# A change to a kernel

A Trainium2 kernel in raw Bass. Each change is traced through the code before it is run; then its result is given, and at the end why.

## The inputs

From the reference program:

~~~python
kernel_name = 'mk_seq_postln_d2_jaxref_r4_7f2bab'
~~~

The reference program's inputs, by name, type and shape:

~~~text
L0_attn_x: float32 [4, 1024, 256]
L0_attn_w_qkv: float32 [768, 256]
L0_attn_w_out: float32 [256, 256]
L0_ffn_W_r: float32 [256, 256]
L0_ffn_W_k: float32 [256, 256]
L0_ffn_W_v: float32 [256, 256]
L0_ffn_mu_r: float32 [256]
L0_ffn_mu_k: float32 [256]
L1_attn_Wq: float32 [256, 256]
L1_attn_bq: float32 [256]
L1_attn_Wk: float32 [256, 256]
L1_attn_bk: float32 [256]
L1_attn_Wv: float32 [256, 256]
L1_attn_bv: float32 [256]
L1_attn_Wo: float32 [256, 256]
L1_attn_bo: float32 [256]
L1_attn_random_features: float32 [16, 64]
L1_ffn_ln1_g: float32 [256]
L1_ffn_ln1_b: float32 [256]
L1_ffn_Wqkv: float32 [256, 768]
L1_ffn_Wproj: float32 [256, 256]
L1_ffn_ln2_g: float32 [256]
L1_ffn_ln2_b: float32 [256]
L1_ffn_Wgate: float32 [256, 8]
L1_ffn_W1: float32 [8, 256, 1024]
L1_ffn_b1: float32 [8, 1024]
L1_ffn_W2: float32 [8, 1024, 256]
L1_ffn_b2: float32 [8, 256]
~~~

## The kernel

This version passes the check below. Parts that the changes do not touch are left out, as marked.

~~~python
from collections import namedtuple
from contextlib import ExitStack
import numpy as np
import concourse.bass as bass
from concourse import mybir
ALU = mybir.AluOpType
ACT = mybir.ActivationFunctionType
AX = mybir.AxisListType
F32 = mybir.dt.float32
BF16 = mybir.dt.bfloat16
U32 = mybir.dt.uint32
P = 128
B, T, D = 4, 1024, 256
NT = T // P
NC = D // P
H, HD = 16, 16
HG = 4
NG = H // HG
WINDOW = 64
HALF = HD // 2
SCALE = HD ** -0.5
# ... lines 22 to 28 stand in the diff
N = B * T
CAP = 2 * N // E_
NF = F_ // P
# ... lines 32 to 34 left out
BANK = 512
DROPPED = 65536.0
def named(things):
    return namedtuple("Named", list(things))(*things.values())
# ... lines 39 to 49 left out
def dve_chain(dve, sem):
# ... lines 51 to 53 left out
        ins.then_inc(sem, 1)
        dve.wait_ge(sem, count[0])
# ... lines 56 to 62 stand in the diff
        mine = self.kinds.setdefault(x[0], [])
        self.steps[x] = Step(engine, cost, [y for y in after if y is not None] + mine[-1:])
        mine.append(x)
    def arrange(self):
        steps = self.steps
        order = {x: n for k in self.kinds.values() for n, x in enumerate(k)}
        followers = {x: [] for x in steps}
        for x, st in steps.items():
            for y in st.after:
                followers[y].append(x)
        waiting = {x: len(followers[x]) for x in steps}
        urgent, ends = {}, [x for x in steps if not followers[x]]
        while ends:
            x = ends.pop()
            st = steps[x]
# ... lines 78 to 83 left out
        for kind, xs in self.kinds.items():
            queues.setdefault(steps[xs[0]].engine, []).append([list(reversed(xs))])
        free_at, done, banks, bank_free = {}, {}, {}, {b: 0.0 for b in self.BANKS}
        self.program = {e: [] for e in ("PE", "DVE", "ACT", "POOL", "SP")}
        self.bank, self.after, used = {}, {}, {}
        issue_of = {(r,) + x[1:]: x for k, r in self.TAKEN_BY.items() for x in self.kinds.get(k, [])}
        now, left = 0.0, len(steps)
        while left:
            soonest, moved = None, False
            for engine, lists in queues.items():
                at = free_at.get(engine, 0.0)
                best = None
                for (q,) in lists:
                    if not q:
                        continue
# ... lines 99 to 105 stand in the diff
                        ready = max(ready, bank_free[b])
                    start = max(at, ready)
                    if start > now:
                        soonest = start if soonest is None else min(soonest, start)
                    elif best is None or urgent[x] > urgent[best[0]]:
                        best = (x, q)
                if best is not None:
# ... lines 113 to 116 left out
                    end = now + steps[x].cost
                    free_at[engine] = done[x] = end
                    self.program[engine].append(x)
# ... lines 120 to 129 left out
        self.order = order
# ... lines 131 to 145 left out
class Plan(Planner):
# ... lines 147 to 154 left out
        self.windowed, self.fetched = windowed, fetched
        self.groups = len(windowed)
# ... lines 157 to 168 left out
    def place_of(self, g):
        return self.of_kind[self.windowed[g]].index(g)
# ... lines 171 to 190 left out
    def describe(self):
        groups, windowed, add = self.groups, self.windowed, self.add
# ... lines 193 to 196 left out
        def name(kind, *at):
            x = (kind,) + at
            return x if x in self.steps else None
# ... lines 200 to 202 left out
        if fetched:
            add(("source",), "SP", 6.0)
            for y in range(2):
                for c in range(NC):
                    add(("fetch", y, c), "PE", 0.45, ("source",))
                    add(("refill", y, c), "ACT", 0.6, ("fetch", y, c))
        def prep(j):
            for t in range(NT):
                n = NT * j + t
# ... lines 212 to 218 stand in the diff
                    q = t // 2
                    m = 4 * j + q
                    add(("high", j, q), "ACT", 0.62, ("turn", j, t), *[name("load", g, a, 5, None if g else 1)
                                                                      for g in (2 * j - 2, 2 * j - 1) if j for a in range(2)])
                    add(("rest", j, q), "DVE", 0.7, ("high", j, q), name("low", *divmod(m - 2, 4)) if m >= 2 else None)
                    add(("mid", j, q), "ACT", 0.55, ("rest", j, q))
                    add(("low", j, q), "POOL", 1.2, ("mid", j, q))
                if j == 0 and t % 4 == 3:
                    load(0, t // 4)
            for g in (2 * j, 2 * j + 1):
                if g:
                    load(g)
        def load(g, y=None):
            last = ("power",) + self.last_piece(g - RING, 1) if g >= RING else None
            q = 3 if y is None else 2 * y + 1
# ... lines 234 to 237 left out
        def unit(g, h):
# ... lines 239 to 253 left out
            add(("spread", g, h), "SP", 0.5, ("lines", g, h))
        def softmax(g, h):
            mine = (g, h)
            cells = self.query_cells(g, h)
            for t, a, e in cells:
                i = self.cells.index((g, h, t))
                for x in self.pieces(g, a, e):
                    n, w = len(x[0]), e - a
                    add(("exp", g, h, t, x), "PE", 0.03 + n * (w + (w if windowed[g] else 0)) * 0.00042, ("spread", g, h))
                    add(("power", g, h, t, x), "ACT", 0.18 + n * w * 0.00085, ("exp", g, h, t, x),
                        name("values", *self.cells[i - CELLS]) if i >= CELLS else None)
                clear = self.diagonal((g, h, t))
                if clear:
                    add(("clear", g, h, t), "POOL", 0.75, ("power", g, h, t, x))
                add(("values", g, h, t), "PE", 0.1 + (e - a) * 0.0017, ("clear", g, h, t) if clear else ("power", g, h, t, x),
# ... lines 269 to 275 stand in the diff
                add(("keep", g - 1, h), "ACT", 0.6, ("back", g - 1, h))
        prep(0)
        prep(1)
        for n in range(groups + 1):
            for h in range(2):
                if n < groups:
# ... lines 282 to 289 stand in the diff
            self.add((name + "_root", h), "ACT", 0.5, (name + "_var", h))
            self.add((name + "_scale", h), "DVE", 1.1, (name + "_root", h))
            for out in applied:
                for t in range(4 * h, 4 * h + 2):
                    read = (("x3_act", t), ("x3_dve", t + 2)) if out == "h" else (("x4", 2 * h + 1),) * 2 if out == "z" else ((), ())
                    self.add((out + "_act", t), "ACT", 0.58, (name + "_scale", h), read[0] or None)
                    self.add((out + "_dve", t + 2), "DVE", 0.41, (name + "_scale", h), read[1] or None)
    def describe_route(self):
        add = self.add
        add(("x3_in",), "SP", 3.0)
# ... lines 300 to 324 left out
    def describe_layer(self):
        add = self.add
# ... lines 327 to 365 left out
            add(("residual", h), "POOL", 2.4, ("x2_turn", h, 1))
        for h in range(2):
# ... lines 368 to 374 stand in the diff
        for h in range(2):
            for c in range(NC):
# ... lines 377 to 381 left out
        add(("kv",), "PE", 3.5, ("k_feat", 3), ("v1_sum", 3), *routed)
# ... lines 383 to 386 left out
        add(("a_take",), "ACT", 0.6, ("a",))
        for k in range(4):
# ... lines 389 to 397 stand in the diff
                add(("h_turn", h, c), "PE", 0.45, ("proj", self.of_kind[False][-1] // 2, NT - 1) if self.of_kind[False] else None, ("h_act", 4 * h + 1), ("h_dve", 4 * h + 3))
                add(("h_take", h, c), "ACT", 0.78, ("h_turn", h, c),
                    ("proj", self.of_kind[False][-1] // 2, NT - 1) if self.of_kind[False] else None)
    def diagonal(self, cell):
        g, h, t = cell
        return not self.windowed[g] and P * t >= BANK * h
# ... lines 404 to 406 left out
    def wait_bank(self, pe, x, s):
        y = self.after[x]
        if y is not None and y[0] not in LAYER_KINDS:
            pe.wait_ge({"proj": s.pj_read, "fetch": s.fetched, "max": s.max_read, "rows": s.rows_read, "exp": s.exp_done,
                        "out": s.out_read, "back": s.back_read}[y[0]], self.order[y] + 1)
        elif y is not None:
            self.done(pe, s, self.TAKEN_BY[y[0]], *y[1:])
    def done(self, eng, s, *x):
        eng.wait_ge(s._asdict()[SIGNAL.get(x[0], x[0])], self.order[x] + 1)
SLOTS_OF = (((0, 1, 2), (3, 4), (5,)), ((0, 3, 5), (1, 4), (2,)))
def attend_and_pass_on(nc, u, s, windowed, ahead=None, next_x=None, route=None, later=None, slots_gathered=None, slots_dram=None, z_dram=None,
                       x4_dram=None):
    plan = Plan(windowed, next_x is not None, route is not None)
    groups, order = plan.groups, plan.order
# ... lines 421 to 438 left out
    def load_done(eng, g, y=None):
        if g:
            eng.wait_ge(loaded[g], 16 * 2 * SLOTS)
        else:
            for n in range(2) if y is None else (y,):
                eng.wait_ge(loaded[groups + n], 16 * 2 * SLOTS)
# ... lines 445 to 450 left out
    def half(h):
        return slice(BANK * h, BANK * h + BANK)
    def four(h):
        return slice(4 * h, 4 * h + 4)
    def product(pe, out, lhs, rhs, k):
        for t in range(2):
            for c in range(NC):
                ins = pe.matmul(out[:, D * t:D * t + D], lhs[:, c, P * (2 * k + t):P * (2 * k + t + 1)], rhs[:, c, :],
# ... lines 459 to 464 left out
    def by_features(pe, out, weights, x, h, c):
        for a in range(NC):
            ins = pe.matmul(out, weights[:, a, P * c:P * c + P], x[:, a, half(h)], start=(a == 0), stop=(a == NC - 1))
        return ins
    norm_of = {"z": 1, "n1": 0, "n2": 0, "n3": 0}
# ... lines 470 to 476 stand in the diff
        return 2 if name == "n3" else 1
    sem = s._asdict()
    xa = u.xa[:, :, 1:T + 1]
    with nc.Block() as block:
        @block.sync
        def _(sp):
            for x in plan.program["SP"]:
                kind = x[0]
                if kind == "source":
                    sp.dma_start(u.src[:, :, :], next_x.rearrange("o (t p) d -> p (o t) d", p=P)).then_inc(s.src_in, 16)
                elif kind == "load":
                    _, g, a, slot, y = x
                    part = [slot in slots for slots in SLOTS_OF[a]].index(True)
                    sp.wait_ge((s.high_done, s.mid_done, s.low_done)[part], 4 * (g // 2) + (4 if y is None else 2 * y + 2))
                    if g >= RING:
                        sp.wait_ge(s.exp_done, order[("power",) + plan.last_piece(g - RING, 1)] + 1)
                    cols = slice(0, T) if y is None else slice(BANK * y, BANK * y + BANK)
                    sp.dma_start(u.qk[g % RING][HD * slot:HD * slot + HD, HG * a:HG * a + HG, cols],
                                 u.split[HG * HD * (g % 2):HG * HD * (g % 2 + 1), a, part, cols]
                                 ).then_inc(loaded[g if g else groups + y], 16)
                elif kind == "spread":
                    _, g, h = x
                    n = unit_number(g, h)
                    sp.wait_ge(s.rows_read, n + 1)
# ... lines 501 to 507 stand in the diff
                    done(sp, "x3_dve", 7)
                    sp.dma_start(x4_dram[bass.ds(ahead * T, T), :].rearrange("(t p) d -> p t d", p=P), u.x3[:, :, :]
# ... lines 510 to 516 stand in the diff
                    done(sp, "z_dve", 7)
                    sp.dma_start(z_dram[bass.ds(route * T, T), :].rearrange("(t p) d -> p t d", p=P), u.y[:, :, :]
                                 ).then_inc(s.z_out, 16)
            for n in range(2):
                if groups:
                    sp.wait_ge(rows_sent[n], 16 * groups)
            if ahead is not None:
                sp.wait_ge(s.x3_out, 16)
            if route is not None:
                sp.wait_ge(s.x4_out, 16)
                sp.wait_ge(s.z_out, 16)
        @block.tensor
        def _(pe):
            for x in plan.program["PE"]:
                kind = x[0]
                if x in plan.bank:
                    plan.wait_bank(pe, x, s)
                if kind in LAYER_KINDS:
# ... lines 535 to 558 left out
                    elif kind == "o_turn":
                        pe.wait_ge(s.out_read, order[("divide", plan.of_kind[True][-1], x[1])] + 1)
                        ins = turned(pe, out, u.o, x[1], 1)
                    elif kind == "pj":
                        done(pe, "o_take", x[1] // 2)
                        pe.wait_ge(s.back_read, order[("keep", plan.of_kind[True][0], x[1] // 2)] + 1)
# ... lines 565 to 642 left out
                elif kind == "turn":
                    t = x[2]
                    pe.wait_ge(s.added, n + 1)
# ... lines 646 to 671 left out
                elif kind == "exp":
# ... lines 673 to 675 left out
                    if windowed[g]:
                        pe.matmul(out, u.id16[:, :], u.mask_k[:, :, a - P * t:e - P * t], start=True, stop=True,
                                  skip_group_check=True)
                    for i, h in enumerate(heads):
                        ins = pe.matmul(out[:, i, :], q[0:KM, HG + h, P * t:P * t + P], q[0:KM, h, a:e],
                                        start=not windowed[g], stop=True, skip_group_check=True)
                    ins.then_inc(s.exp_ready, 1)
                elif kind == "values":
                    h2, t = x[2:]
                    t0 = plan.query_cells(g, h2)[0][0]
                    a, e = [c[1:] for c in plan.query_cells(g, h2) if c[0] == t][0]
                    if plan.diagonal(x[1:]):
                        pe.wait_ge(s.cleared, order[("clear", g, h2, t)] + 1)
                    else:
                        pe.wait_ge(s.exp_done, order[("power", g, h2, t, plan.pieces(g, a, e)[-1])] + 1)
# ... lines 691 to 697 stand in the diff
                elif kind == "out":
                    h2 = x[2]
                    pe.wait_ge(s.o_read, n + 1)
                    for t in range(4):
                        ins = pe.transpose(u.psum[:, plan.bank[x], P * t:P * t + P],
                                           u.ot_sb[:, BANK * h2 + P * t:BANK * h2 + P * t + P], u.id32[:, :])
                    ins.then_inc(s.out_ready, 1)
                elif kind == "back":
                    y = x[2]
                    pe.wait_ge(s.out_read, order[("divide", g + 1, y)] + 1)
                    for t in range(4):
                        ins = pe.transpose(u.psum[:, plan.bank[x], P * t:P * t + P], o_of(g)[:, 4 * y + t, 0:P], u.id32[:, :])
                    ins.then_inc(s.back_ready, 1)
        @block.scalar
        def _(act):
# ... lines 713 to 719 left out
            for x in plan.program["ACT"]:
                kind = x[0]
                if kind in LAYER_KINDS:
# ... lines 723 to 732 left out
                    elif kind == "x2_take":
                        done(act, "mix_r", 1)
                        ins = take(x, "x2_turn", xa[:, x[2], half(x[1])])
                    elif kind == "h_take":
                        if projected[False]:
                            act.wait_ge(s.pj_ready, projected[False])
                        ins = take(x, "h_turn", u.xt[:, x[2], half(x[1])], u.ln1g, u.ln1b)
                    elif kind.endswith("_root"):
                        name, h = norm_step(x)
                        w, n = u.norms[norm_of[name]], both(name)
                        done(act, name + "_var", h)
                        link(act.activation(w.lnv[:, 0:n, four(h)], w.var[:, 0:n, four(h)], ACT.Ln))
                        ins = act.activation(w.root[:, 0:n, four(h)], w.lnv[:, 0:n, four(h)], ACT.Exp, scale=-0.5)
                    elif kind.endswith("_act"):
                        out, t = norm_step(x)
                        name, n = which[out]
                        w = u.norms[norm_of[name]]
# ... lines 750 to 757 stand in the diff
                        done(act, "top")
                        ins = act.activation(u.gexp[:, :, :], u.gexp[:, :, :], ACT.Exp)
# ... lines 760 to 762 left out
                    elif kind == "r_abs":
                        done(act, "r", x[1])
                        ins = act.activation(pair(u.o, x[1]), bank_of("r", x[1]), ACT.Abs)
                    elif kind == "r_exp":
                        done(act, "r_abs", x[1])
                        ins = act.activation(pair(u.o, x[1]), pair(u.o, x[1]), ACT.Exp, scale=-1.0)
                    elif kind == "r_ln":
                        done(act, "r_exp", x[1])
                        ins = act.activation(pair(u.o, x[1]), pair(u.o, x[1]), ACT.Ln, bias=u.one[:, :])
                    elif kind == "r_gate":
                        done(act, "r_low", x[1])
                        ins = act.activation(pair(u.o, x[1]), pair(u.o, x[1]), ACT.Exp)
                    elif kind == "k1_exp":
                        k = x[1]
# ... lines 777 to 783 stand in the diff
                            done(act, *product_read)
                        ins = act.activation(xa[:, c, half(h)], bank_of("q1", h, c), ACT.Exp, bias=u.bq[:, c:c + 1])
                    elif kind == "m_take":
                        done(act, "m")
                        ins = act.activation(u.mt[:, :, :].rearrange("p c x -> p (c x)"), bank_of("m")[:, 0:D], ACT.Copy)
# ... lines 789 to 794 left out
                n = order[x]
                if kind == "power":
# ... lines 797 to 800 left out
                    if i >= CELLS and heads[0] == 0:
                        act.wait_ge(s.pv_done, i - CELLS + 1)
# ... lines 803 to 814 left out
                elif kind == "lines":
# ... lines 816 to 818 left out
                    act.activation(u.mrow[n % 2][0:3 * HG, :], rows_bank(("rows",) + x[1:]), ACT.Copy).then_inc(s.rows_read, 1)
                elif kind == "collect":
                    h2 = x[2]
                    act.wait_ge(s.pv_done, order[("values", g, h2, plan.query_cells(g, h2)[-1][0])] + 1)
                    if g:
                        act.wait_ge(s.out_ready, order[("out", g - 1, h2)] + 1)
# ... lines 825 to 838 left out
        def _(dve):
            link = dve_chain(dve, s.chain)
            def parts_of_maxima(n, g, h):
                dve.wait_ge(s.max_read, order[("reduce", g, 4 * h + 3,
# ... lines 843 to 856 left out
            def sum_and_stats(x, product_kind, base, out, w):
                k = x[1]
                done(dve, product_kind, k)
                chained(dve.tensor_tensor(pair(out, k), bank_of(product_kind, k), pair(base, k), ALU.add))
                for t in (2 * k, 2 * k + 1):
                    ins = dve.bn_stats(w.bn[:, t, :], out[:, t, :])
                return ins
            for x in plan.program["DVE"]:
                kind = x[0]
# ... lines 866 to 872 stand in the diff
                        done(dve, "residual", x[1] // 2)
                        ins = sum_and_stats(x, "out1", u.src, u.src, u.norms[0])
                    elif kind == "stats2":
                        k = x[1]
                        done(dve, "y2", k)
                        for t in (2 * k, 2 * k + 1):
                            ins = dve.bn_stats(u.norms[0].bn[:, t, :], u.src[:, t, :])
                    elif kind.endswith("_var"):
                        name, h = norm_step(x)
                        w = u.norms[norm_of[name]]
# ... lines 883 to 889 left out
                    elif kind.endswith("_scale"):
                        name, h = norm_step(x)
                        w, n = u.norms[norm_of[name]], both(name)
# ... lines 893 to 901 left out
                    elif kind.endswith("_dve"):
                        out, t = norm_step(x)
                        name, n = which[out]
                        w = u.norms[norm_of[name]]
# ... lines 906 to 913 stand in the diff
                        h = x[1]
                        done(dve, "x1_take", h, 1)
                        if h:
                            done(dve, "r", 1)
                        elif route is not None:
                            done(dve, "logits")
                        ins = dve.tensor_tensor(u.dx[:, :, :], xa[:, :, half(h)], u.xa[:, :, half(h)], ALU.subtract)
                    elif kind == "mix_k":
# ... lines 922 to 925 left out
                        for c in range(NC):
                            ins = dve.scalar_tensor_tensor(u.xk[:, c, :], u.dx[:, c, :], u.muk[:, c:c + 1], u.xa[:, c, half(h)],
# ... lines 928 to 934 left out
                    elif kind == "r_low":
                        k = x[1]
                        done(dve, "r_ln", k)
                        ins = dve.scalar_tensor_tensor(pair(u.o, k), bank_of("r", k), 0.0, pair(u.o, k), ALU.min, ALU.subtract)
                    elif kind == "gated":
# ... lines 940 to 942 left out
                        ins = dve.tensor_tensor(pair(u.o, k), bank_of("v0", k), pair(u.o, k), ALU.mult)
                    elif kind == "k1_sum":
# ... lines 945 to 948 left out
                        ins = dve.tensor_tensor(u.kfeat[:, half(k)].rearrange("p (t d) -> p t d", t=2), bank_pair("k1", k),
                                                u.bk[:, :].unsqueeze(1).broadcast_to([P, 2, D]), ALU.add)
# ... lines 951 to 957 stand in the diff
                        done(dve, "v1", k)
                        ins = dve.tensor_tensor(u.o[:, 2 * k:2 * k + 2, :], bank_pair("v1", k),
                                                u.bv[:, :].unsqueeze(1).broadcast_to([P, 2, D]), ALU.add)
                    elif kind == "q_feat":
                        _, h, c = x
                        done(dve, "q_low", h, c)
                        ins = dve.scalar_tensor_tensor(xa[:, c, half(h)], bank_of("q1", h, c), u.bq_plus[:, c:c + 1],
                                                       xa[:, c, half(h)], ALU.add, ALU.max)
                    elif kind == "kv_mask":
                        done(dve, "kv")
                        ins = dve.tensor_tensor(u.kvm[:, :, :], bank_of("kv")[:, 0:D].rearrange("p (c x) -> p c x", c=NC),
# ... lines 969 to 997 left out
                    elif kind == "place":
# ... lines 999 to 1010 left out
                        dve.wait_ge(slots_gathered, 16 * TOPK * NT * (route + 1))
# ... lines 1012 to 1016 left out
                        dve.tensor_scalar(u.next_token[:, :], u.next_token[:, :], float(T), None, ALU.add)
# ... lines 1018 to 1022 left out
                n = order[x]
                if kind == "rotate":
                    t = x[2]
                    r = u.psum[:, plan.bank[("proj", g, t)], :]
                    dve.wait_ge(s.pj_ready, n + 1)
                    if n >= 2:
                        dve.wait_ge(s.added, n - 1)
                    dve.tensor_tensor(u.product[n % 2][:, :, :, :],
# ... lines 1031 to 1039 stand in the diff
                    dve.wait_ge(s.high_done, n + 1)
                    if n >= 2:
                        dve.wait_ge(s.low_done, n - 1)
# ... lines 1043 to 1053 left out
                elif kind == "divide":
                    h2 = x[2]
                    dve.wait_ge(s.out_ready, n + 1)
                    if route is not None and not windowed[g] and not plan.place_of(g):
# ... lines 1058 to 1063 stand in the diff
                    link(dve.reciprocal(u.rden[:, :, :], r[:, :, :, HD]))
                    k = HG * HD * plan.place_of(g)
                    dve.tensor_tensor(
                        o_of(g)[:, 4 * h2:4 * h2 + 4, k:k + HG * HD].rearrange("p t (h d) -> p t h d", h=HG),
                        r[:, :, :, 0:HD], u.rden[:, :, :].unsqueeze(3).broadcast_to([P, 4, HG, HD]),
                        ALU.mult).then_inc(s.out_read, 1)
        @block.gpsimd
        def _(pool):
            none = pool.to_reg(0.0)
            for x in plan.program["POOL"]:
                kind = x[0]
                if kind in LAYER_KINDS:
                    if kind == "scatter":
                        _, k, t = x
                        pool.indirect_dma_start(
                            out=slots_dram, out_offset=bass.IndirectOffsetOnAxis(ap=u.write_at[:, k, t:t + 1], axis=0),
                            in_=u.entry[:, k, t, :], in_offset=None, bounds_check=E_ * CAP - 1, oob_is_err=False
                        ).then_inc(slots_gathered, 16)
# ... lines 1082 to 1088 stand in the diff
                        ins = pool.tensor_tensor(u.xk[:, c, :], u.xk[:, c, :], u.xk[:, c, :],
                                                 ALU.mult)
                    elif kind == "y2":
                        k = x[1]
                        done(pool, "gated", k)
                        ins = pool.tensor_tensor(pair(u.src, k), pair(u.o, k), pair(u.src, k), ALU.add)
                    elif kind == "residual":
                        h = x[1]
                        done(pool, "x2_turn", h, 1)
                        ins = pool.tensor_tensor(u.src[:, four(h), :], u.src[:, four(h), :],
                                                 u.bo[:, :].unsqueeze(1).broadcast_to([P, 4, D]), ALU.add)
# ... lines 1100 to 1106 left out
                if x[0] == "clear":
                    _, g, h2, t = x
                    a, e = [c[1:] for c in plan.query_cells(g, h2) if c[0] == t][0]
                    pool.wait_ge(s.exp_done, order[("power", g, h2, t, plan.pieces(g, a, e)[-1])] + 1)
# ... lines 1111 to 1113 left out
                elif x[0] == "add":
# ... lines 1115 to 1123 left out
                    ins.then_inc(s.added, 1)
# ... lines 1125 to 1131 left out
def constants():
# ... lines 1133 to 1142 left out
    return {
# ... lines 1144 to 1152 left out
        "c_spare_rows": np.zeros((P, D), np.float32),
    }
def sbuf(nc, ctx, made, name, shape, dtype=F32):
    made[name] = ctx.enter_context(nc.sbuf_tensor(f"b_{name}", shape, dtype))
def attention_buffers(nc, ctx, u):
    sbuf(nc, ctx, u, "cossin", [P, 2, NT, HG * HD])
# ... lines 1159 to 1161 left out
    sbuf(nc, ctx, u, "causal_q", [P, P], BF16)
    sbuf(nc, ctx, u, "src", [P, NT, D])
# ... lines 1164 to 1170 stand in the diff
    sbuf(nc, ctx, u, "ot_sb", [P, T])
    sbuf(nc, ctx, u, "split", [P, 2, 3, T], BF16)
    sbuf(nc, ctx, u, "rden", [P, 4, HG])
    for name, shape, dtype, n in (("product", [P, 2, 4, HG * HD], F32, 2), ("rot", [P, 2, P], F32, 2), ("mparts", [P, 4, 3 * HG], BF16, 2),
                                  ("mrow", [3 * HG, BANK], BF16, 2),
                                  ("rest", [P, 2, 2 * P], F32, 2),
                                  ("qk", [P, 2 * HG, T], BF16, RING), ("probs", [P, HG, BANK], F32, CELLS)):
# ... lines 1178 to 1181 left out
    u["ot"] = psum[:, 4:6, :].rearrange("p a x -> p (a x)")
# ... lines 1183 to 1190 left out
def take_turned(act, dst, u, s, before, gain=None, offset=None, chunks=range(NC)):
    for h in range(2):
        for n, c in enumerate(chunks):
# ... lines 1194 to 1197 left out
            else:
                act.activation(d, u.psum[:, 2 * c + h, :], ACT.Identity, scale=gain[:, c:c + 1],
                               bias=offset[:, c:c + 1]).then_inc(s.taken, 1)
def pair(x, k):
    return x[:, 2 * k:2 * k + 2, :].rearrange("p t d -> p (t d)")
# ... lines 1203 to 1221 left out
def experts(nc, u, s, slots_gathered, slots_dram, z_dram, w1_dram, b1_dram, w2_dram, b2_dram, x4_dram):
    weights_in = (s.w0_in, s.w1_in)
    gathered = (s.x0_gathered, s.x1_gathered)
    with nc.Block() as block:
# ... lines 1226 to 1300 left out
        def _(act):
            def take(e):
                for h in range(2):
                    for c in range(NC):
                        act.wait_ge(s.turned, 4 * e + 2 * h + c + 1)
                        act.activation(u.xgt[:, c, BANK * h:BANK * h + BANK], u.psum[:, 4 + 2 * c + h, :], ACT.Identity,
                                       scale=u.ln2g[:, c:c + 1], bias=u.ln2b[:, c:c + 1]).then_inc(s.taken, 1)
            act.wait_ge(s.consts_in, 32)
            take(0)
            for e in range(E_):
                if e:
                    act.wait_ge(s.y_ready, 4 * e)
                for n in range(NF):
                    for h in range(2):
                        k = 2 * n + h
                        act.wait_ge(s.h_ready, 16 * e + k + 1)
                        act.activation(u.hid[:, n, BANK * h:BANK * h + BANK], u.psum[:, k % 4, :], ACT.Gelu,
                                       bias=u.b1[:, NF * e + n:NF * e + n + 1]).then_inc(s.h_done, 1)
# ... lines 1319 to 1321 left out
        def _(dve):
# ... lines 1323 to 1331 left out
            for e in range(E_):
                for q in range(4):
# ... lines 1334 to 1336 left out
                    dve.tensor_tensor(u.ye[q][:, :, :], u.psum[:, q, :].rearrange("p (t d) -> p t d", t=2),
                                      u.b2b[:, e:e + 1, :].broadcast_to([P, 2, D]), ALU.add).then_inc(s.y_added, 1)
# ... lines 1339 to 1346 left out
def last_norm(nc, u, s, x4_dram, out_dram):
    halves = 2 * B
    rows_in = [h for n, h in s._asdict().items() if n.startswith("x")]
    with nc.Block() as block:
        @block.sync
        def _(sp):
            def rows(dram, h):
                return dram[BANK * h:BANK * h + BANK, :].rearrange("(t p) d -> p t d", p=P)
            for h in range(halves):
                sp.dma_start(u.rows[:, 4 * h:4 * h + 4, :], rows(x4_dram, h)).then_inc(rows_in[h], 16)
# ... lines 1357 to 1363 left out
        def _(act):
            def apply(h):
                act.wait_ge(s.scale_ready, h + 1)
                for t in range(2):
                    i = 4 * h + t
                    ins = act.activation(u.rows[:, i, :], u.rows[:, i, :], ACT.Identity, scale=u.scales[:, i:i + 1],
                                         bias=u.shifts[:, i:i + 1])
                ins.then_inc(s.out_ready, 1)
            for h in range(halves):
# ... lines 1373 to 1376 left out
                act.activation(u.last_root[:, four], u.last_ln[:, four], ACT.Exp, scale=-0.5).then_inc(s.root_ready, 1)
# ... lines 1378 to 1381 left out
        def _(dve):
# ... lines 1383 to 1393 left out
            def scale(h):
                four = slice(4 * h, 4 * h + 4)
                root, half = u.last_root[:, four], u.scales[:, four]
# ... lines 1397 to 1412 left out
def lasting_buffers(nc, ctx, u):
# ... lines 1414 to 1418 left out
    u["psum"] = ctx.enter_context(nc.psum_tensor("b_psum", [P, 8, BANK], F32))
def layer_buffers(nc, ctx, u):
    for name in "wout wr wk0 wv0 wq1 wk1 wv1 wo1 wproj".split():
        sbuf(nc, ctx, u, name, [P, NC, D])
# ... lines 1423 to 1428 left out
    sbuf(nc, ctx, u, "minus", [P, 1])
    for name in "bk bv bo".split():
        sbuf(nc, ctx, u, name, [P, D])
# ... lines 1432 to 1438 stand in the diff
            ("place", [P, TOPK, NT], F32), ("keep", [P, TOPK, NT], F32),
            ("gsum", [P, NT], F32), ("count", [P, E_], F32), ("chosen", [P, NT, E_], BF16), ("before", [P, E_], BF16),
            ("next_token", [P, NT], U32), ("iota", [P, E_], F32), ("upto", [P, P], BF16), ("ones16", [P, P], BF16)):
        sbuf(nc, ctx, u, name, shape, dtype)
    sbuf(nc, ctx, u, "early", [P, NT * D])
# ... lines 1444 to 1450 stand in the diff
    def parts(whole):
        at = [0]
        def some(*shape):
            size = int(np.prod(shape))
            x = whole[:, at[0]:at[0] + size]
            at[0] += size
            assert at[0] <= NC * D
# ... lines 1458 to 1471 left out
def set_up(nc, ctx, made, a, slots_dram, z_dram, x4_dram, later):
# ... lines 1473 to 1482 left out
    with nc.Block() as block:
        @block.sync
        def _(sp):
# ... lines 1486 to 1491 left out
            for j in range(P // HD):
                sp.dma_start(u.rft[:, HD * j:HD * j + HD], a["rft"]).then_inc(loaded, 16)
# ... lines 1494 to 1531 left out
def two_layers(nc, a, out):
    slots_dram = nc.dram_tensor("slots", (E_ * CAP, 2), U32, kind="Internal").ap()
    z_dram = nc.dram_tensor("normed", (N + P, D), F32, kind="Internal").ap()
    x4_dram = nc.dram_tensor("before_last_norm", (N + P, D), F32, kind="Internal").ap()
# ... lines 1536 to 1623 left out
~~~

## The check

Each version is built for the chip and then run in the instruction-level simulator with its race detector on. The run must end, and the outputs must be finite and agree with the reference within bounds. A version can fail by a data race, a semaphore race, a deadlock, NaN or inf, wrong values, a read of memory that it has not written, or a refusal by the build. The simulator fills memory that was never written with NaN and refuses most reads of bytes that still belong to an earlier tile. The race detector takes semaphore waits and drains, with what follows from them, as order. Queue order serves between TensorE's matmuls and transposes, except in the row-tile case below; on another engine it does not order a compute instruction's write after an earlier compute instruction's read, whatever the distance. It also counts as data races, when nothing orders them, two engines on one PSUM bank and 32-partition quadrant, reads included; two matmuls from different row tiles of one tiling mode into one bank and quadrant; and two Pool instructions in which different Q7 cores both read or both write the same 16 partitions, the cores being counted from each operand's start partition. A wait on an engine's compute instruction covers its earlier compute instructions. Most reads of SBUF or PSUM bytes last written under another tensor's name are refused, padding included.

## Change 1, to the kernel above

~~~diff
--- before.py
+++ after.py
@@ -22,7 +22,7 @@
 SLOTS = 6
 KS = SLOTS * HD
 KM = KS + 3
-RING = 2
+RING = 3
 CELLS = 3
 WQ = P + WINDOW
 E_, F_, TOPK = 8, 1024, 2
@@ -56,7 +56,7 @@
     return link
 Step = namedtuple("Step", "engine cost after")
 class Planner:
-    LANDING = 3.0
+    LANDING = {"load": 9.0, "spread": 2.2, "source": 3.0, "x3_in": 3.0, "x3_out": 3.0, "x4_out": 3.0, "z_out": 3.0}
     def begin(self):
         self.steps, self.kinds = {}, {}
     def add(self, x, engine, cost, *after):
@@ -99,7 +99,7 @@
                     x = q[-1]
                     if any(y not in done for y in steps[x].after):
                         continue
-                    ready = max([done[y] + (0.0 if steps[y].engine == engine else self.LANDING if steps[y].engine == "SP"
+                    ready = max([done[y] + (0.0 if steps[y].engine == engine else self.LANDING[y[0]] if steps[y].engine == "SP"
                                             else 0.12) for y in steps[x].after], default=0.0)
                     if x[0] in self.TAKEN_BY:
                         b = min(bank_free, key=lambda k: bank_free[k])
@@ -212,7 +212,7 @@
                 add(("proj", j, t), "PE", 0.66, *(fetched if windowed[2 * j] else ()),
                     name("load", 2 * j - 1, 1, 5, None) if t == 0 else None)
                 add(("rotate", j, t), "DVE", 0.98, ("proj", j, t), name("add", *divmod(n - 2, NT)) if n >= 2 else None,
-                    name("values", 2 * j - 5, 1, NT - 1) if j >= 3 else None)
+                    name("values", 2 * j - 3, 1, NT - 1) if j >= 2 else None)
                 add(("add", j, t), "POOL", 0.88, ("rotate", j, t), name("turn", *divmod(n - 2, NT)) if n >= 2 else None)
                 add(("turn", j, t), "PE", 0.25, ("add", j, t), name("rest", *divmod(n // 2 - 1, 4)) if t % 2 == 0 and n else None)
                 if t % 2:
@@ -269,7 +269,7 @@
                     name("collect", g - 1, h))
             add(("collect", g, h), "ACT", 0.62, ("values", g, h, cells[-1][0]), name("out", g - 1, h))
             add(("out", g, h), "PE", 0.45, ("collect", g, h),
-                *([name("z_out"), name("z_turn", 1, 1), name("x4", 3)] if not windowed[g] else []))
+                *([name("x4_out")] if windowed[g] else [name("z_out"), name("z_turn", 1, 1), name("x4", 3)]))
             add(("divide", g, h), "DVE", 0.75, ("out", g, h))
             if windowed[g] and self.place_of(g) == 1:
                 add(("back", g - 1, h), "PE", 0.45, ("divide", g, h), ("proj", self.of_kind[True][-1] // 2, NT - 1))
@@ -282,8 +282,8 @@
                     unit(n, h)
                 if n:
                     softmax(n - 1, h)
-            if n >= 2 and 2 * n < groups:
-                prep(n)
+            if n in (2, 4) and n + 2 < groups:
+                prep(n // 2 + 1)
     def describe_norm(self, name, after, applied):
         for h in range(2):
             self.add((name + "_var", h), "DVE", 0.8, (after, 2 * h + 1))
@@ -368,7 +368,8 @@
             for k in (2 * h, 2 * h + 1):
                 add(("k1", k), "PE", 1.75, ("x2_take", h, 1), ("r", 3), ("v0", 3))
                 add(("k1_sum", k), "DVE", 0.7, ("k1", k), ("r", 3), ("v0", 3))
-                add(("k1_exp", k), "ACT", 0.55, ("k1_sum", k), ("k_feat", k - 2) if k >= 2 else None)
+                add(("k1_exp", k), "ACT", 0.55, ("k1_sum", k), ("k_feat", k - 2) if k >= 2 else None,
+                    ("add", self.groups // 2 - 1, NT - 1))
                 add(("k_feat", k), "DVE", 0.6, ("k1_exp", k))
                 add(("v1", k), "PE", 1.75, ("x2_take", h, 1))
                 add(("v1_sum", k), "DVE", 0.7, ("v1", k))
@@ -389,9 +390,6 @@
             add(("out1", k), "PE", 1.75, ("a_take",), ("q_feat", k // 2, 1))
             add(("y3", k), "DVE", 1.55, ("out1", k), ("residual", k // 2))
         self.describe_norm("n3", "y3", ("x3", "h"))
-        if ("x4_out",) in self.steps:
-            for x in (("x3_act", 0), ("x3_dve", 2)):
-                self.steps[x].after.append(("x4_out",))
         add(("x3_out",), "SP", 0.5, ("x3_act", 5), ("x3_dve", 7))
         for h in range(2):
             for c in range(NC):
@@ -470,7 +468,6 @@
     stats_of = {"z": "oc_y", "n1": "y1", "n2": "stats2", "n3": "y3"}
     which = {"z": ("z", 0), "x1": ("n1", 0), "x2": ("n2", 0), "x3": ("n3", 0), "h": ("n3", 1)}
     places = {"z": (u.y, u.y), "x1": (u.src, u.src), "x2": (u.src, u.src), "x3": (u.src, u.x3), "h": (u.src, u.src)}
-    before_x3 = ("x4_out",) in plan.steps
     def norm_step(x):
         return x[0].split("_")[0], x[1]
     def both(name):
@@ -501,7 +498,7 @@
                     sp.dma_start(u.qk[g % RING][KS:KS + 3, 0:HG, BANK * h:BANK * h + BANK], u.mrow[n % 2][0:3 * HG, :]
                                  ).then_inc(rows_sent[n % 2], 16)
                 elif kind == "x3_in":
-                    sp.dma_start(u.x3[:, :, :], x4_dram[bass.ds(route * T, T), :].rearrange("(t p) d -> p t d", p=P)
+                    sp.dma_start(u.o[:, :, :], x4_dram[bass.ds(route * T, T), :].rearrange("(t p) d -> p t d", p=P)
                                  ).then_inc(s.x3_in, 16)
                 elif kind == "x3_out":
                     done(sp, "x3_act", 5)
@@ -510,7 +507,7 @@
                                  ).then_inc(s.x3_out, 16)
                 elif kind == "x4_out":
                     done(sp, "x4", 3)
-                    sp.dma_start(x4_dram[bass.ds(route * T, T), :].rearrange("(t p) d -> p t d", p=P), u.x3[:, :, :]
+                    sp.dma_start(x4_dram[bass.ds(route * T, T), :].rearrange("(t p) d -> p t d", p=P), u.o[:, :, :]
                                  ).then_inc(s.x4_out, 16)
                 else:
                     done(sp, "z_act", 5)
@@ -691,7 +688,7 @@
                     if g:
                         pe.wait_ge(s.o_read, unit_number(g - 1, h2) + 1)
                     for h in range(HG):
-                        ins = pe.matmul(u.ot[32 * h:32 * h + 32, a:e], u.v[:, g % 6, t, (HD + 1) * h:(HD + 1) * h + 32],
+                        ins = pe.matmul(u.ot[32 * h:32 * h + 32, a:e], u.v[:, g % 4, t, (HD + 1) * h:(HD + 1) * h + 32],
                                         probs_of(x[1:])[:, h, a - BANK * h2:e - BANK * h2], start=(t == t0), stop=True,
                                         tile_position=(0, 32 * h), skip_group_check=True)
                     ins.then_inc(s.pv_done, 1)
@@ -750,8 +747,6 @@
                         done(act, name + "_scale", t // 4)
                         if out == "z":
                             done(act, "x4", 2 * (t // 4) + 1)
-                        if out == "x3" and before_x3:
-                            act.wait_ge(s.x4_out, 16)
                         ins = act.activation(places[out][1][:, t, :], places[out][0][:, t, :], ACT.Identity,
                                              scale=w.rstd[:, n, t:t + 1], bias=w.shift[:, n, t:t + 1])
                     elif kind == "gexp":
@@ -777,7 +772,8 @@
                         done(act, "k1_sum", k)
                         if k >= 2:
                             done(act, "k_feat", k - 2)
-                        ins = act.activation(u.kexp[:, k % 2, :], u.kfeat[:, half(k)], ACT.Exp, bias=u.minus[:, :])
+                        act.wait_ge(s.added, NT * (groups // 2))
+                        ins = act.activation(u.kexp[k % 2], u.kfeat[:, half(k)], ACT.Exp, bias=u.minus[:, :])
                     elif kind == "q_exp":
                         _, h, c = x
                         for product_read in ("q1", h, 1), ("k1", 2 * h + 1), ("v1", 2 * h + 1):
@@ -866,7 +862,7 @@
                 if kind in LAYER_KINDS:
                     if kind == "oc_y":
                         dve.wait_ge(s.x3_in, 16)
-                        ins = sum_and_stats(x, "oc_pj", u.x3, u.y, u.norms[1])
+                        ins = sum_and_stats(x, "oc_pj", u.o, u.y, u.norms[1])
                     elif kind == "y1":
                         ins = sum_and_stats(x, "pj", u.src, u.src, u.norms[0])
                     elif kind == "y3":
@@ -906,8 +902,6 @@
                         done(dve, name + "_scale", t // 4)
                         if out == "z":
                             done(dve, "x4", 2 * (t // 4) + 1)
-                        if out == "x3" and before_x3:
-                            dve.wait_ge(s.x4_out, 16)
                         ins = dve.tensor_scalar(places[out][1][:, t, :], places[out][0][:, t, :], w.mv[:, t, 0:1],
                                                 w.rstd[:, n, t:t + 1], ALU.subtract, ALU.mult)
                     elif kind == "dx":
@@ -951,7 +945,7 @@
                     elif kind == "k_feat":
                         k = x[1]
                         done(dve, "k1_exp", k)
-                        ins = dve.scalar_tensor_tensor(u.kfeat[:, half(k)], u.kexp[:, k % 2, :], 1.0, u.kfeat[:, half(k)],
+                        ins = dve.scalar_tensor_tensor(u.kfeat[:, half(k)], u.kexp[k % 2], 1.0, u.kfeat[:, half(k)],
                                                        ALU.min, ALU.max)
                     elif kind == "v1_sum":
                         k = x[1]
@@ -1031,9 +1025,9 @@
                                       r[:, 0:256].rearrange("p (a y) -> p a y", a=4).unsqueeze(1).broadcast_to([P, 2, 4, 64]),
                                       u.cossin[:, :, t, :].unsqueeze(2).broadcast_to([P, 2, 4, 64]), ALU.mult
                                       ).then_inc(s.product_done, 1)
-                    if g >= 3:
-                        dve.wait_ge(s.pv_done, order[("values", 2 * g - 5, 1, NT - 1)] + 1)
-                    at = 2 * g % 6
+                    if g >= 2:
+                        dve.wait_ge(s.pv_done, order[("values", 2 * g - 3, 1, NT - 1)] + 1)
+                    at = 2 * g % 4
                     dve.tensor_copy(u.v[:, at:at + 2, t, 0:HG * (HD + 1)].rearrange("p g (h d) -> p g h d", h=HG)[:, :, :, 0:HD],
                                     r[:, 256:384].rearrange("p (g h d) -> p g h d", g=2, h=HG)).then_inc(s.pj_read, 1)
                 elif kind == "rest":
@@ -1058,6 +1052,8 @@
                         dve.wait_ge(s.z_out, 16)
                         done(dve, "z_turn", 1, 1)
                         done(dve, "x4", 3)
+                    if route is not None and windowed[g] and not plan.place_of(g):
+                        dve.wait_ge(s.x4_out, 16)
                     if n:
                         dve.wait_ge(s.out_read, n)
                     r = u.psum[:, plan.bank[("out",) + x[1:]], :].rearrange("p (t h x) -> p t h x", t=4, h=HG)
@@ -1082,7 +1078,7 @@
                         continue
                     if kind == "x4":
                         done(pool, "oc_y", x[1])
-                        ins = pool.tensor_tensor(pair(u.x3, x[1]), pair(u.y, x[1]), pair(u.x3, x[1]), ALU.add)
+                        ins = pool.tensor_tensor(pair(u.o, x[1]), pair(u.y, x[1]), pair(u.o, x[1]), ALU.add)
                     elif kind == "square":
                         _, h, c = x
                         done(pool, "relu", h, c)
@@ -1164,7 +1160,7 @@
     sbuf(nc, ctx, u, "xt", [P, NC, T])
     sbuf(nc, ctx, u, "xa", [P, NC, T + 1])
     sbuf(nc, ctx, u, "o", [P, NT, D])
-    sbuf(nc, ctx, u, "v", [P, 6, NT, HG * (HD + 1) + 15])
+    sbuf(nc, ctx, u, "v", [P, 4, NT, HG * (HD + 1) + 15])
     sbuf(nc, ctx, u, "mneg", [P, HG, NT])
     sbuf(nc, ctx, u, "mhalf", [P, HG, NT - 4])
     sbuf(nc, ctx, u, "mrest", [P, 16])
@@ -1432,7 +1428,6 @@
     sbuf(nc, ctx, u, "rft", [64, P])
     sbuf(nc, ctx, u, "blocks", [P, P])
     sbuf(nc, ctx, u, "bg", [P, P])
-    sbuf(nc, ctx, u, "x3", [P, NT, D])
     for name, shape, dtype in (
             ("topi", [P, NT, 8], U32),
             ("expert", [P, TOPK, NT], F32),
@@ -1444,7 +1439,8 @@
     u["xtr"] = u["early"][:, :].rearrange("p (c t) -> p c t", c=NC)
     u["kfeat"] = u["early"][:, :]
     u["dx"], u["xk"] = (u["early"][:, NC * BANK * i:NC * BANK * (i + 1)].rearrange("p (c t) -> p c t", c=NC) for i in range(2))
-    sbuf(nc, ctx, u, "kexp", [P, 2, BANK])
+    u["kexp"] = [x[:, :, :, :].rearrange("p a b c -> p (a b c)") for x in u["product"]]
+    u["x3"] = u["early"][:, :].rearrange("p (t d) -> p t d", d=D)
     sbuf(nc, ctx, u, "am", [P, NC, D])
     sbuf(nc, ctx, u, "kvm_mt", [P, 2, NC, P])
     u["kvm"], u["mt"] = u["kvm_mt"][:, 0, :, :], u["kvm_mt"][:, 1, :, :]
~~~

### Trace

1. Hunks, in order.
   - `RING` goes 2 to 3: `u.qk` has three tiles, and load waits shift.
   - `LANDING` becomes a dict, indexed by `y[0]` in `arrange`.
   - The rotate edge becomes `values(2j-3)` for j >= 2.
   - `out` of windowed groups gains the edge `x4_out`.
   - `prep(2)` and `prep(3)` are described at n = 2 and n = 4.
   - `k1_exp` gains an edge on the last `add`.
   - The x4_out-to-x3 edges and their `before_x3` waits (ACT and DVE) go.
   - `x3_in`, `oc_y`, `x4` and `x4_out` use `u.o` instead of `u.x3`.
   - `u.v` has 4 group slots instead of 6; values and rotate use modulo 4.
   - `k1_exp` waits on `s.added`; `kexp` becomes views of the two `product` tiles.
   - The first windowed divide waits on `x4_out`.
   - `x3` becomes a view of `early`; its own tensor goes.

2. Space. A `qk` tile is 2·4·1024·2 = 16384 bytes per partition, and one is added. `v` drops 2·8·83·4 = 5312, `x3` drops 8·256·4 = 8192, and `kexp` drops 2·512·4 = 4096. The sum dropped is 17600, so the net is 1216 bytes less. The build has room if the kernel before it did.

3. LANDING keys. The SP branches are source, load, spread, x3_in, x3_out, x4_out and a last `else` that sends z. All seven are keys, so the lookup finds each. Whether the omitted lines of `arrange` use `LANDING` as a number cannot be seen.

4. Ring. Group g uses `u.qk[g % 3]`. The load waits `if g >= RING`, for the last power of g-3. Group 3 waits for group 0, group 4 for 1, group 7 for 4. A power follows its exp matmul on PE, so the reads of the old tile are over. `spread` writes rows 96..98 of the same tile; it waits `s.rows_read`, and plan order puts that behind the maxima, which need load(g). `loaded[g]` is indexed by group, so its count of 16·2·SLOTS does not change. The setup of the constant rows of the third tile lies in omitted lines.

5. `v` slots. `at = 2 * g % 4`, g being the pair: pairs 0, 1, 2, 3 write slots 0-1, 2-3, 0-1, 2-3. Pair 2 overwrites groups 0 and 1 and waits for `("values", 1, 1, NT-1)`; pair 3 overwrites groups 2 and 3 and waits for values of group 3. Values are queued group by group, so group 0's are covered. The reader uses `g % 4`: group 5 reads slot 1, where pair 2 put it. The slice for h = 3 is 51:83, within 83.

6. Does `name(...)` return None for an edge not yet described, leaving a wait the plan does not know? At n = 2 the loop has run `softmax(1, h)` before `prep(2)`, so values(1) exists. At n = 4 `softmax(3, h)` has run before `prep(3)`. With 8 groups the condition gives 4 < 8 and 6 < 8; with 4 groups it gives none, and preps 0 and 1 suffice. `unit(4)` comes at n = 4, after prep(2); `unit(6)` after prep(3). The edges exist.

7. Cycle test. rotate(2) needs values(1), which needs qk loads 0 and 1, all in prep(0). rotate(3) needs values(3), which needs load(3), which needs power(0). load(5) needs power(2); load(7) needs power(4), which needs load(4), which needs power(1). No edge runs back. One question remains: could proj(2) fill every bank while rotate(2) waits for values(1), starving exp(1)? proj(2,0) needs load(3), so it starts only after power(0) plus a planned landing of 9. Banks are handed to the most urgent ready step, and exp(1) lies upstream of rotate(2), so once ready it should outrank proj(2). Values themselves use `u.ot`, banks 4 and 5. The chance is small, but the urgency and bank lines are partly omitted.

8. `u.o` as landing place. `x3_in` is the first user in the block; `oc_y` waits `s.x3_in, 16`, reads `u.o`, writes `u.y`. `x4` on Pool does `done(pool, "oc_y", x[1])` and updates `u.o` in place. `x4_out` waits `done(sp, "x4", 3)`, covering x4 0 to 3. The next writer of `u.o` is the windowed divide: place 0 waits `s.x4_out, 16`. The Trainium skill's page on DMA states that a full count of 16 means the data has landed, so the source has been read. Later windowed divides follow on DVE behind that wait. Layer users (`r_abs`, `v1_sum`) come after the windowed output has been turned and projected. At block start `u.o` has no live data: where the previous block ran the layer, kv consumed it, and its consumers end before y3 and x3_out of that block. The same start without a wait serves `source` into `u.src`, and rests on the end of `nc.Block`, whose code is not printed.

9. Can DVE block itself? x4_out needs oc_y on DVE. The edge `name("x4_out")` on every windowed `out` puts the divide after it in the plan. The oc chain belongs to the routed batch, and no printed edge takes it back to a windowed divide.

10. `x3` in `early`. The earlier tenants are xtr, dx, xk and kfeat. `x3_act` waits n3_scale, which follows y3, out1, a_take, a, kv. kv on PE is the last reader of kfeat, since all four k_feat precede it. xk readers end by v0, which k1_sum requires; logits precede dx by `done(dve, "logits")`. The DMA of x3_out is waited for at block end. All views bear the name `early`, so no foreign-name read arises. The removed `before_x3` waits protected only the old shared x3 tensor; x4_out now reads `u.o`, guarded in step 8.

11. `kexp` on `product`. Each tile is 2·4·64 = 512 fp32, the size of `half(k)`. Rotate writes it and Pool's add reads it. `act.wait_ge(s.added, NT * (groups // 2))` is 32 with 8 groups, the total of adds, so both uses are over. `k_feat(k-2)` guards reuse for k = 2 and 3. The matching edge `("add", groups//2-1, NT-1)` keeps the plan acyclic, since no printed attention edge waits for k1. ACT and DVE may both address this SBUF. That `product` is made before `layer_buffers` runs is in omitted lines.

12. Weighing. The riskiest new access is the divide's write to `u.o` beneath the DMA of x4, closed by `dve.wait_ge(s.x4_out, 16)` with its plan edge. What remains are omitted lines (a hard-coded ring size or slot count, the urgency formula) and the bank question of step 7, which would show as a deadlock. The printed lines show no fault, so a pass is forecast.

Verdict before the run: it passes the check (chance of passing: 80 in 100).

### Result

The version passed the check. It also gave the right result on a Trainium2 chip.

## Why change 1 passed

A near version deadlocked:

~~~text
DeadlockException: Deadlock detected!
simulate(): machine quiescent with 15 timeline(s) still parked — deadlock:
  Core 0: DVE waits for PE, PE waits for DVE.
  The program has branches, so an instruction said to be still to come may never run.
  Core 0: DVE is stuck at I-7642 (TensorCopy, kernel.py:1031): round_pv_done (Sem159) is 34 and must be >= 42. PE I-4622 (Matmult, kernel.py:691) would add 1, but comes 10 instructions after I-4610, where PE is stuck; 181 more instructions would add to it.
[cut]
~~~

From that version to this one:

~~~diff
--- before.py
+++ after.py
@@ -57,5 +57,5 @@
 Step = namedtuple("Step", "engine cost after")
 class Planner:
-    LANDING = 3.0
+    LANDING = {"load": 9.0, "spread": 2.2, "source": 3.0, "x3_in": 3.0, "x3_out": 3.0, "x4_out": 3.0, "z_out": 3.0}
     def begin(self):
         self.steps, self.kinds = {}, {}
@@ -100,5 +100,5 @@
                     if any(y not in done for y in steps[x].after):
                         continue
-                    ready = max([done[y] + (0.0 if steps[y].engine == engine else self.LANDING if steps[y].engine == "SP"
+                    ready = max([done[y] + (0.0 if steps[y].engine == engine else self.LANDING[y[0]] if steps[y].engine == "SP"
                                             else 0.12) for y in steps[x].after], default=0.0)
                     if x[0] in self.TAKEN_BY:
@@ -283,6 +283,6 @@
                 if n:
                     softmax(n - 1, h)
-            if n >= 2 and 2 * n < groups:
-                prep(n)
+            if n in (2, 4) and n + 2 < groups:
+                prep(n // 2 + 1)
     def describe_norm(self, name, after, applied):
         for h in range(2):
~~~

The easiest place to break was the `u.v` reuse. With four slots, `rotate` of pair 3 really waits on DVE for `order[("values", 2 * g - 3, 1, NT - 1)]`, that is values of group 3. The planner knows this only through `name("values", 2 * j - 3, 1, NT - 1)`, and `name` returns None if that step is not yet described. `if n in (2, 4) and n + 2 < groups:` with `prep(n // 2 + 1)` describes prep(3) at n = 4, after `softmax(3, h)`, so the edge exists.

The near version called `prep(n)` at n = 3, when the loop had run no further than `softmax(2, h)`. The edge vanished while the wait stayed. Its message fits: DVE is stuck at a TensorCopy needing `pv_done` >= 42, while PE's next values matmul comes ten instructions after the one where PE is stuck, and PE waits for DVE. Values through group 1 cannot number 42, since one per group, half and key tile makes at most 32; two windowed groups at 9 cells and two full ones at 12 would give exactly 42 (likely, as `query_cells` is left out). The rule comes from the code: a wait on an engine for another planned step that has no planner edge, its own or through other steps, can deadlock, unless the plan's handing out of banks covers it. The kernel before named `2 * j - 5`, group 1 for j = 3, described already at n = 2. That the LANDING hunks alone leave the deadlock is not run. The result on the chip was right.

The trace in hindsight. The forecast was right. Step 6 decided it: it asked whether `name` could return None for a step not yet described, and closed it with prep(3) at n = 4 after `softmax(3, h)`; the near version breaks exactly there. Recounted: 1216 bytes net saving, slice 51:83, 512 elements in `product`, 32 adds all hold. Step 12 ranked the divide's write to `u.o` as riskiest rather than this edge.

Step 7's bank question rested on left-out urgency lines, step 4 on the order of maxima and the third tile's constants, step 8 on the block's end, step 11 on buffer creation order. The pass settles that these raise no failure under the check.

To carry over. When a planner drops edges to steps not yet described, and a change shortens a buffer ring so that an engine waits on a later step, check that the description order has already added that step where the edge is named.
